# A change to a kernel

A Trainium2 kernel in Tile for eight cores. Each change is traced through the code before it is run; then its result is given, and at the end why.

## The inputs

From the reference program:

~~~python
kernel_name = 'mk_xattn_ffn_d1_seqx_r4_10a197'
~~~

The reference program's inputs, by name, type and shape, before any split over the cores:

~~~text
x: bfloat16 [16, 112, 256]
ctx_1024: bfloat16 [16, 375, 256]
L0_xattn_w_sim: bfloat16 [768]
L0_xattn_b_sim: bfloat16 [1]
L0_xattn_W_qv: bfloat16 [1024, 256]
L0_xattn_b_qv: bfloat16 [256]
L0_ffn_ln1_w: bfloat16 [4, 256]
L0_ffn_ln2_w: bfloat16 [4, 256]
L0_ffn_wq: bfloat16 [4, 256, 1024]
L0_ffn_wk: bfloat16 [4, 256, 256]
L0_ffn_wv: bfloat16 [4, 256, 256]
L0_ffn_wo: bfloat16 [4, 1024, 256]
L0_ffn_wr: bfloat16 [4, 256, 8]
L0_ffn_wg: bfloat16 [4, 8, 256, 512]
L0_ffn_wu: bfloat16 [4, 8, 256, 512]
L0_ffn_wd: bfloat16 [4, 8, 512, 256]
~~~

## The kernel

This version passes the check below.

~~~python
import numpy as np
import concourse.bass as bass
import concourse.tile as tile
from concourse import mybir
F32 = mybir.dt.float32
F16 = mybir.dt.float16
BF16 = mybir.dt.bfloat16
U32 = mybir.dt.uint32
I32 = mybir.dt.int32
OP = mybir.AluOpType
AF = mybir.ActivationFunctionType
AX = mybir.AxisListType
S = 112
D = 256
NB = 2
L = 4
E = 8
C = 64
LAG = 6
LIMIT = float(C)
CTX = 375
CT = 3
CP = 125
EPS = 1e-5
SHARD = ("core_a", "core_b", "hbm")
def input_shard_spec():
    return {"x": (SHARD, None, None), "ctx_1024": (SHARD, None, None)}
def _tables():
    r = np.arange(128) % 64
    a, b, c = r // 32, (r % 32) // 16, r % 16
    inv = (np.float32(1.0) / np.float32(10000.0) ** (np.arange(0, 64, 2, dtype=np.float32) / np.float32(64))).astype(np.float32)
    f = (np.arange(S, dtype=np.float32)[None, :] * inv[a * 16 + c][:, None]).astype(np.float32)
    cos = np.cos(f).astype(np.float32)
    sin = (np.sin(f) * np.where(b == 0, -1.0, 1.0)[:, None]).astype(np.float32)
    return np.concatenate([cos, sin, cos * np.float32(0.125), sin * np.float32(0.125)], axis=1)
class K:
    def __init__(self, tc, ins, outs):
        self.tc, self.nc, self.ins, self.outs = tc, tc.nc, ins, outs
    def focus(self, b):
        self.wk, self.sm, self.ps = self.ak[b], self.sa[b], self.pb[b]
        if self.mks:
            self.mk = self.mks[b]
    def ptile(self, shape, dt, name):
        return self.ps.tile(shape, dt, name=name, tag="p")
    def consts(self):
        nc, p, ins = self.nc, self.cp, self.ins
        self.mhalf = p.tile([128, 1], F32, name="mhalf")
        nc.gpsimd.memset(self.mhalf[:], -0.5)
        self.identf = p.tile([128, 128], F32, name="identf")
        self.identh = p.tile([128, 128], F16, name="identh")
        self.identb = p.tile([128, 128], BF16, name="identb")
        self.mask = p.tile([S, 4, S], BF16, name="mask")
        nc.gpsimd.memset(self.identf[:], 0.0)
        nc.gpsimd.affine_select(out=self.identf[:], in_=self.identf[:], compare_op=OP.not_equal, fill=1.0,
                                base=0, pattern=[[-1, 128]], channel_multiplier=1)
        nc.vector.tensor_copy(self.identh[:], self.identf[:])
        nc.vector.tensor_copy(self.identb[:], self.identf[:])
        nc.gpsimd.memset(self.mask[:], 0.0)
        nc.gpsimd.affine_select(out=self.mask[:], in_=self.mask[:], compare_op=OP.is_ge, fill=-1.0e9,
                                base=0, pattern=[[0, 4], [-1, S]], channel_multiplier=1)
        cs = nc.inline_tensor(_tables(), name="rope_cs")
        self.cs = p.tile([128, 4, S], F32, name="cs")
        nc.scalar.dma_start(self.cs[:], cs[:].rearrange("p (two s) -> p two s", two=4))
        self.one1 = p.tile([1, 1], F32, name="one1")
        nc.vector.memset(self.one1[:], 1.0)
        self.onesb = p.tile([1, S], BF16, name="onesb")
        nc.vector.memset(self.onesb[:], 1.0)
        self.onesh = p.tile([S, 1], F16, name="onesh")
        nc.vector.memset(self.onesh[:], 1.0)
        self.iota8 = p.tile([S, 8], F32, name="iota8")
        nc.gpsimd.iota(self.iota8[:], pattern=[[1, 8]], base=0, channel_multiplier=0,
                       allow_small_or_imprecise_dtypes=True)
        self.iota64 = p.tile([S, 1, C], F32, name="iota64")
        nc.gpsimd.iota(self.iota64[:], pattern=[[0, 1], [1, C]], base=1, channel_multiplier=0,
                       allow_small_or_imprecise_dtypes=True)
        self.utri = p.tile([S, S], F16, name="utri")
        nc.gpsimd.memset(self.utri[:], 1.0)
        nc.gpsimd.affine_select(out=self.utri[:], in_=self.utri[:], compare_op=OP.is_ge, fill=0.0,
                                base=0, pattern=[[1, S]], channel_multiplier=-1)
        self.cmax = [p.tile([S, E], F32, name=f"cmax{b}") for b in range(NB)]
        for b in range(NB):
            nc.vector.memset(self.cmax[b][:], 0.0)
        self.wrf = p.tile([128, L, 2, E], F32, name="wrf")
        rows = p.tile([22, 128], BF16, name="rows")
        nc.sync.dma_start(rows[0:6, :], ins["L0_xattn_w_sim"][:].rearrange("(r f) -> r f", f=128))
        nc.sync.dma_start(rows[6:14, :], ins["L0_ffn_ln1_w"][:].rearrange("l (k f) -> (l k) f", f=128))
        nc.sync.dma_start(rows[14:22, :], ins["L0_ffn_ln2_w"][:].rearrange("l (k f) -> (l k) f", f=128))
        ps = self.ptile([128, 512], BF16, "ps_rows")
        nc.tensor.transpose(ps[:, 0:22], rows[:, :], self.identb[0:22, 0:22])
        self.cols = p.tile([128, 22], F32, name="cols")
        nc.vector.tensor_copy(self.cols[:], ps[:, 0:22])
        self.bqv = p.tile([1, D], BF16, name="bqv")
        nc.sync.dma_start(self.bqv[:], ins["L0_xattn_b_qv"][:].rearrange("(o f) -> o f", o=1))
        bs = p.tile([1, 1], BF16, name="bs")
        nc.sync.dma_start(bs[:], ins["L0_xattn_b_sim"][:].rearrange("(o f) -> o f", o=1))
        self.bs = bs
        self.bsim = p.tile([1, 1], F32, name="bsim")
        self.wqv = self.wp.tile([128, 8, D], BF16, name="wqv", tag="wo")
        self.wr = p.tile([128, L, 2, E], BF16, name="wr")
    def late_loads(self):
        nc, ins = self.nc, self.ins
        nc.scalar.activation(self.bsim[:], self.bs[:], AF.Copy)
        nc.scalar.dma_start(self.wqv[:], ins["L0_xattn_W_qv"][:, :].rearrange("(k p) f -> p k f", p=128))
        nc.scalar.dma_start(self.wr[:], ins["L0_ffn_wr"][:, :, :].rearrange("l (k p) e -> p l k e", p=128))
        nc.gpsimd.tensor_tensor(self.wrf[:].rearrange("p l k e -> p (l k) e"),
                                self.wr[:].rearrange("p l k e -> p (l k) e"),
                                self.cols[:, 14:22].unsqueeze(2).to_broadcast([128, 2 * L, E]), OP.mult)
    def rsqrt(self, out, in_):
        self.nc.gpsimd.tensor_scalar(out, in_, EPS, None, OP.add)
        return self.nc.gpsimd.tensor_tensor(out, out, self.mhalf[0:S, :], OP.pow)
    def normalise(self, x, out):
        nc = self.nc
        st = self.sm.tile([S, 6], F32, name="bnst")
        mv = self.sm.tile([S, 2], F32, name="bnmv")
        rs = self.sm.tile([S, 1], F32, name="lnrs")
        nc.vector.bn_stats(st[:], x)
        nc.vector.bn_aggr(mv[:], st[:])
        self.lastpow = self.rsqrt(rs[:], mv[:, 1:2])
        nc.vector.tensor_scalar(out[:], x, mv[:, 0:1], rs[:], OP.subtract, OP.mult)
        return rs
    def layernorm(self, x, name):
        nc = self.nc
        e = self.xk.tile([S, D], F32, name=name)
        self.normalise(x, e)
        return e
    def transpose_f32(self, e):
        ps = self.ptile([128, 2, S], F32, "psT")
        for k in range(2):
            self.nc.tensor.transpose(ps[:, k, :], e[:, k * 128:(k + 1) * 128], self.identf[0:S, 0:S])
        return ps
    def xsplit(self, src, shape, name):
        return self.split(src, shape, name, pool=self.xk)
    def split(self, src, shape, name, pool_lo=False, pool=None, two=True):
        wk = pool or self.wk
        hi = wk.tile(shape, F16, name=name + "h")
        self.nc.scalar.activation(hi[:], src, AF.Copy)
        if not two:
            return (hi,)
        lo = wk.tile(shape, F16, name=name + "l")
        eng = self.nc.gpsimd if pool_lo else self.nc.vector
        eng.tensor_tensor(lo[:], src, hi[:], OP.subtract)
        return hi, lo
    def xattn_load(self, b):
        nc, ins = self.nc, self.ins
        x = self.wk.tile([S, D], BF16, name=f"x{b}", bufs=1)
        (nc.sync if b == 0 else nc.scalar).dma_start(x[:], ins["x"][b, :, :])
        ctx = self.wk.tile([CP, CT, D], BF16, name=f"ctx{b}", bufs=1)
        (nc.sync if b == 0 else nc.scalar).dma_start(ctx[:], ins["ctx_1024"][b, :, :].rearrange("(p t) d -> p t d", t=CT))
        return x, ctx
    def xattn(self, b, x, ctx):
        nc = self.nc
        self.focus(b)
        ctxT = self.xk.tile([128, 2, CT, CP], BF16, name="ctxT")
        for k in range(2):
            ps = self.ptile([128, CT, 128], BF16, "psc")
            for t in range(CT):
                nc.tensor.transpose(ps[:, t, 0:CP], ctx[:, t, k * 128:(k + 1) * 128], self.identb[0:CP, 0:CP])
            nc.scalar.activation(ctxT[:, k, :, :], ps[:, :, 0:CP], AF.Copy)
        e = self.es[b]
        ps = self.transpose_f32(e)
        ew = self.xk.tile([128, 2, S], F32, name="ew")
        for k in range(2):
            nc.vector.tensor_scalar(ew[:, k, :], ps[:, k, :], self.cols[:, 4 + k:5 + k], self.cols[:, 2 + k:3 + k],
                                    OP.mult, OP.add)
        eT = self.xk.tile([128, 2, S], F32, name="eT")
        nc.scalar.activation(eT[:], ps[:], AF.Copy)
        wh, wl = self.xsplit(ew[:], [128, 2, S], "ew")
        sim = self.ptile([S, CT * CP], F32, "sim")
        n = 0
        for k in range(2):
            for op in (wh, wl):
                nc.tensor.matmul(sim[:], op[:, k, :], ctxT[:, k, :, :].rearrange("p t c -> p (t c)"),
                                 start=(n == 0), stop=(n == 3))
                n += 1
        pst = self.ptile([128, 512], F32, "pst")
        for k in range(2):
            nc.tensor.matmul(pst[0:S, 0:1], eT[:, k, :], self.cols[:, k:k + 1], start=(k == 0), stop=(k == 1))
        ew1 = self.sm.tile([S, 1], F32, name="ew1")
        nc.vector.tensor_copy(ew1[:], pst[0:S, 0:1])
        negm = self.sm.tile([S, 1], F32, name="xnegm")
        nc.vector.tensor_reduce(negm[:], sim[:], AX.X, OP.max, negate=True)
        p = self.xk.tile([S, CT * CP], F32, name="xp")
        ssum = self.sm.tile([S, 1], F32, name="xsum")
        nc.scalar.activation(p[:], sim[:], AF.Exp, bias=negm[:], accum_out=ssum[:])
        m = self.sm.tile([S, 1], F32, name="xm")
        nc.vector.tensor_sub(m[:], ew1[:], negm[:])
        nc.vector.reciprocal(ssum[:], ssum[:])
        pn = self.xk.tile([S, CT * CP], F16, name="xpn")
        nc.vector.tensor_scalar(pn[:], p[:], ssum[:], None, OP.mult)
        pst2 = self.ptile([128, 512], F32, "pst2")
        nc.tensor.matmul(pst2[0:1, 0:S], m[:], self.identf[0:S, 0:S], start=True, stop=True)
        row = self.sm.tile([1, S], F32, name="xrow")
        nc.vector.tensor_scalar(row[:], pst2[0:1, 0:S], self.bsim[:], None, OP.add)
        nrm = self.sm.tile([1, 1], F32, name="xnrm")
        nc.vector.tensor_reduce(nrm[:], row[:], AX.X, OP.max, negate=True)
        brow = self.sm.tile([1, S], F32, name="xbrow")
        bsum = self.sm.tile([1, 1], F32, name="xbsum")
        nc.scalar.activation(brow[:], row[:], AF.Exp, bias=nrm[:], accum_out=bsum[:])
        ps = self.ptile([CP, CT, S], F16, "psp")
        for t in range(CT):
            nc.tensor.transpose(ps[:, t, :], pn[:, t * CP:(t + 1) * CP], self.identh[0:S, 0:S])
        pT = self.xk.tile([CP, CT, S], F16, name="xpT")
        nc.vector.tensor_copy(pT[:], ps[:])
        hq = self.ptile([128, 2, S], F32, "hq")
        for k in range(2):
            for t in range(CT):
                nc.tensor.matmul(hq[:, k, :], ctx[:, t, k * 128:(k + 1) * 128], pT[:, t, :],
                                 start=(t == 0), stop=(t == CT - 1))
        nc.vector.reciprocal(bsum[:], bsum[:])
        nc.vector.tensor_scalar(brow[:], brow[:], bsum[:], None, OP.mult)
        pst3 = self.ptile([128, 512], F32, "pst3")
        nc.tensor.matmul(pst3[0:S, 0:1], brow[:], self.one1[:], start=True, stop=True)
        bcol = self.sm.tile([S, 1], F32, name="xbcol")
        nc.vector.tensor_copy(bcol[:], pst3[0:S, 0:1])
        pst4 = self.ptile([128, 512], F32, "pst4")
        for k in range(2):
            nc.tensor.matmul(pst4[:, k:k + 1], e[:, k * 128:(k + 1) * 128], bcol[:], start=True, stop=True)
        eh, el = self.xsplit(eT[:], [128, 2, S], "e")
        hqh, hql = self.xsplit(hq[:], [128, 2, S], "hq")
        ehq = self.xk.tile([128, 2, S], F32, name="ehq")
        nc.vector.tensor_tensor(ehq[:], eT[:], hq[:], OP.mult)
        ehqh, ehql = self.xsplit(ehq[:], [128, 2, S], "ehq")
        hc = self.sm.tile([128, 2], F32, name="xhc")
        nc.vector.tensor_copy(hc[:], pst4[:, 0:2])
        ehc = self.xk.tile([128, 2, S], F32, name="ehc")
        for k in range(2):
            nc.vector.tensor_scalar(ehc[:, k, :], eT[:, k, :], hc[:, k:k + 1], None, OP.mult)
        ehch, ehcl = self.xsplit(ehc[:], [128, 2, S], "ehc")
        po = self.ptile([S, D], F32, "xpo")
        nc.tensor.matmul(po[:], self.onesb[:], self.bqv[:], start=True, stop=False)
        feats = [(0, eh, el), (1, hqh, hql), (3, ehch, ehcl), (2, ehqh, ehql)]
        n = 0
        for i, *f in feats:
            for j in range(2):
                for k in range(2):
                    n += 1
                    nc.tensor.matmul(po[:], f[j][:, k, :], self.wqv[:, 2 * i + k, :], start=False, stop=(n == 16))
        x1 = self.rp.tile([S, D], F32, name=f"x1_{b}")
        nc.vector.tensor_tensor(x1[:], po[:], x[:], OP.add)
        X = self.rp.tile([S, D], F32, name=f"X_{b}", bufs=2)
        rs = self.normalise(x1[:], X)
        ms = self.sm.tile([S, 1], F32, name="ms0")
        nc.vector.tensor_tensor(ms[:], rs[:], rs[:], OP.mult)
        nc.vector.tensor_scalar(ms[:], ms[:], -EPS, 1.0, OP.mult, OP.add)
        self.rsqrt(ms[:], ms[:])
        self.ms0[b] = ms
        return x1, X
    def load_attn_w(self, l, after=None):
        nc, ins = self.nc, self.ins
        w = {}
        wq0 = self.wp.tile([128, 2, 1024], BF16, name="wq0", bufs=1)
        nc.sync.dma_start(wq0[:], ins["L0_ffn_wq"][l, :, :].rearrange("(k p) f -> p k f", p=128))
        wk0 = self.wp.tile([128, 2, 256], BF16, name="wk0", bufs=1)
        nc.sync.dma_start(wk0[:], ins["L0_ffn_wk"][l, :, :].rearrange("(k p) f -> p k f", p=128))
        wv = self.wp.tile([128, 2, 256], BF16, name="wv")
        nc.sync.dma_start(wv[:], ins["L0_ffn_wv"][l, :, :].rearrange("(k p) f -> p k f", p=128))
        wo = self.wp.tile([128, 8, 256], BF16, name="wo")
        src = ins["L0_ffn_wo"][l, :, :].rearrange("(p h i d) f -> h d p i f", p=2, h=2, i=4)
        for h in range(2):
            for pr in range(2):
                nc.sync.dma_start(wo[h * 64:(h + 1) * 64, 4 * pr:4 * pr + 4, :], src[h, :, pr, :, :])
        wqk = self.wp.tile([128, 2, 10, 128], BF16, name="wqk")
        for k in range(2):
            for pr in range(2):
                for h in range(2):
                    s4 = wq0[:, k, (2 * pr + h) * 256:(2 * pr + h + 1) * 256].rearrange(
                        "p (i b a c) -> p i a b c", i=4, b=2, a=2, c=16)
                    for a in range(2):
                        cpy = nc.gpsimd.tensor_copy(
                            wqk[:, k, 4 * pr:4 * pr + 4, h * 64 + a * 32:h * 64 + a * 32 + 32].rearrange(
                                "p i (b c) -> p i b c", b=2), s4[:, :, a, :, :])
                        if after is not None:
                            self.tc.add_manual_dep(cpy.ins, after.ins.name, mybir.DependencyInfo(
                                mybir.DependencyClass.NoSync, mybir.DependencyReason.DATA), reason="order")
            for h in range(2):
                s4 = wk0[:, k, :].rearrange("p (g h b a c) -> p h a g b c", g=2, h=2, b=2, a=2, c=16)
                for a in range(2):
                    cpy = nc.gpsimd.tensor_copy(
                        wqk[:, k, 8:10, h * 64 + a * 32:h * 64 + a * 32 + 32].rearrange("p g (b c) -> p g b c", b=2),
                        s4[:, h, a, :, :, :])
                    if after is not None:
                        self.tc.add_manual_dep(cpy.ins, after.ins.name, mybir.DependencyInfo(
                            mybir.DependencyClass.NoSync, mybir.DependencyReason.DATA), reason="order")
        return dict(wqk=wqk, wv=wv, wo=wo)
    def load_moe_w(self, l):
        nc, ins = self.nc, self.ins
        out = []
        for e in range(E):
            wg = self.wp.tile([128, 2, 512], BF16, name="wg", bufs=9)
            nc.sync.dma_start(wg[:], ins["L0_ffn_wg"][l, e, :, :].rearrange("(k p) f -> p k f", p=128))
            wu = self.wp.tile([128, 2, 512], BF16, name="wu", bufs=9)
            nc.sync.dma_start(wu[:], ins["L0_ffn_wu"][l, e, :, :].rearrange("(k p) f -> p k f", p=128))
            wd = self.wp.tile([128, 4, 256], BF16, name="wd", bufs=9)
            nc.sync.dma_start(wd[:], ins["L0_ffn_wd"][l, e, :, :].rearrange("(k p) f -> p k f", p=128))
            out.append((wg, wu, wd))
        return out
    def rms_n(self, X, ms=None):
        nc = self.nc
        if ms is not None:
            xn = self.wk.tile([S, D], F32, name="xn")
            nc.vector.tensor_scalar(xn[:], X[:], ms[:], None, OP.mult)
            return xn
        junk = self.wk.tile([S, D], F32, name="junk", bufs=1)
        ms = self.sm.tile([S, 1], F32, name="ms")
        nc.scalar.activation(junk[:], X[:], AF.Square, scale=1.0 / 16.0, accum_out=ms[:])
        self.rsqrt(ms[:], ms[:])
        self.rs = ms
        xn = self.wk.tile([S, D], F32, name="xn")
        nc.vector.tensor_scalar(xn[:], X[:], ms[:], None, OP.mult)
        return xn
    def rms_T(self, X, wcol, two=True, ms=None):
        nc = self.nc
        ps = self.transpose_f32(self.rms_n(X, ms))
        hi = self.wk.tile([128, 2, S], F16, name="hh", bufs=2)
        lo = self.wk.tile([128, 2, S], F16, name="hl", bufs=2) if two else None
        for k in range(2):
            w = self.cols[:, wcol + k:wcol + k + 1]
            nc.scalar.activation(hi[:, k, :], ps[:, k, :], AF.Copy, scale=w)
            if two:
                nc.vector.scalar_tensor_tensor(lo[:, k, :], ps[:, k, :], w, hi[:, k, :], OP.mult, OP.subtract)
        return (hi, lo) if two else (hi,)
    def attn(self, b, l, X, w, ms=None):
        nc = self.nc
        self.focus(b)
        full = l < 2
        hs = self.rms_T(X, 6 + 2 * l, full, ms)
        nh = len(hs)
        qk = self.wk.tile([128, 10, S], F32 if full else F16, name="qk")
        def rope(j0, nj):
            ps = self.ptile([128, 4, S], F32, "psq")
            for j in range(nj):
                n = 0
                for k in range(2):
                    for op in hs:
                        nc.tensor.matmul(ps[:, j, :], w["wqk"][:, k, j0 + j, :], op[:, k, :], start=(n == 0),
                                         stop=(n == 2 * nh - 1))
                        n += 1
            c0 = 2 if j0 == 8 else 0
            dst = self.wk.tile([128, 4, S], F32, name="rope")[:, 0:nj, :]
            fin = qk[:, j0:j0 + nj, :]
            rot = self.wk.tile([128, 4, S], F32, name="rot")
            nc.vector.stream_shuffle(rot[:, 0:nj, :], ps[:, 0:nj, :], [i ^ 16 for i in range(32)])
            nc.vector.tensor_tensor(dst, ps[:, 0:nj, :], self.cs[:, c0:c0 + 1, :].to_broadcast([128, nj, S]), OP.mult)
            nc.vector.tensor_tensor(rot[:, 0:nj, :], rot[:, 0:nj, :], self.cs[:, c0 + 1:c0 + 2, :].to_broadcast([128, nj, S]), OP.mult)
            nc.vector.tensor_tensor(fin, dst, rot[:, 0:nj, :], OP.add)
        def vproj():
            vps = self.ptile([S, D], F32, "vps")
            n = 0
            for k in range(2):
                for op in hs:
                    nc.tensor.matmul(vps[:], op[:, k, :], w["wv"][:, k, :], start=(n == 0), stop=(n == 2 * nh - 1))
                    n += 1
            vs = self.split(vps[:], [S, D], "v", two=l < 2)
            return vs
        pT = self.pT[b]
        o32 = self.wk.tile([S, 16, 64], F32, name="o32", bufs=1)
        def scores(pr):
            tiles = [self.ptile([S, 4, S], F32, "pss") for h in range(2)]
            for ps in tiles:
                nc.tensor.matmul(ps[:], self.identb[0:S, 0:S], self.mask[:], start=True, stop=False)
            for i in range(4):
                for h, ps in enumerate(tiles):
                    nc.tensor.matmul(ps[:, i, :], qk[h * 64:h * 64 + 64, 4 * pr + i, :], qk[h * 64:h * 64 + 64, 8 + pr, :],
                                     start=False, stop=(i == 3))
            res = []
            for ps in tiles:
                negm = self.sm.tile([S, 4], F32, name="negm", bufs=4)
                nc.vector.tensor_reduce(negm[:], ps[:], AX.X, OP.max, negate=True)
                res.append((ps, negm))
            return res
        def exps(pr, res):
            p = self.wk.tile([S, 2, 4, S], F16, name="p", bufs=2)
            psum = self.sm.tile([S, 8], F32, name="psum")
            for h in range(2):
                ps, negm = res[h]
                for i in range(4):
                    nc.scalar.activation(p[:, h, i, :], ps[:, i, :], AF.Exp, bias=negm[:, i:i + 1],
                                         accum_out=psum[:, 4 * h + i:4 * h + i + 1])
            return p, psum
        def p_T(pr, p):
            ps = self.ptile([S, 8, S], F16, "pspt")
            for i in range(8):
                nc.tensor.transpose(ps[:, i, :], p[:, i // 4, i % 4, :], self.identh[0:S, 0:S])
            nc.scalar.activation(pT[:, 8 * pr:8 * pr + 8, 0:S], ps[:], AF.Copy)
        def av_out(pr, psum):
            av = self.ptile([128, 8, 64], F32, "av")
            for i in range(8):
                hd = 8 * pr + i
                g = 2 * pr + i // 4
                for j, v in enumerate(vs):
                    nc.tensor.matmul(av[:, i, :], pT[:, hd, :], v[:, g * 64:g * 64 + 64], start=(j == 0),
                                     stop=(j == len(vs) - 1))
            rs = self.sm.tile([S, 8], F32, name="avr")
            nc.vector.reciprocal(rs[:], psum[:])
            dst = o32[:, 8 * pr:8 * pr + 8, :].rearrange("p (i h) d -> p h i d", h=2)
            nc.vector.tensor_tensor(dst, av[0:S, :, :].rearrange("p (h i) d -> p h i d", h=2),
                                    rs[:].rearrange("p (h i) -> p h i", h=2).unsqueeze(3).to_broadcast([S, 2, 4, 64]), OP.mult)
        def o_T(pr):
            ps = self.ptile([128, 4, S], F32, "pso")
            for i in range(4):
                hd = 8 * pr + 2 * i
                nc.tensor.transpose(ps[:, i, :], o32[:, hd:hd + 2, :].rearrange("p h d -> p (h d)"), self.identf[0:S, 0:S])
            oT.append(self.split(ps[:], [128, 4, S], "oT", two=l < 2))
        oT = []
        yield
        rope(8, 2)
        yield
        rope(0, 4)
        yield
        p0, sum0 = exps(0, scores(0))
        yield
        rope(4, 4)
        yield
        vs = vproj()
        r1 = scores(1)
        yield
        p_T(0, p0)
        p1, sum1 = exps(1, r1)
        yield
        av_out(0, sum0)
        yield
        o_T(0)
        p_T(1, p1)
        yield
        av_out(1, sum1)
        yield
        o_T(1)
        po = self.ptile([S, D], F32, "po")
        for j in range(8):
            for t, o in enumerate(oT[j // 4]):
                nc.tensor.matmul(po[:], o[:, j % 4, :], w["wo"][:, j, :], start=(j == 0 and t == 0),
                                 stop=(j == 7 and t == len(oT[0]) - 1))
        Y = self.rp.tile([S, D], F32, name=f"Y_{b}", bufs=2)
        nc.vector.tensor_tensor(Y[:], po[:], X[:], OP.add)
        nc.vector.tensor_scalar(Y[:], Y[:], -100.0, 100.0, OP.max, OP.min)
        return Y
    def route(self, l, X):
        nc = self.nc
        ps = self.ptile([128, 512], F32, "psM")
        for k in range(2):
            nc.tensor.transpose(ps[:, k * S:(k + 1) * S], X[:, k * 128:(k + 1) * 128], self.identf[0:S, 0:S])
        xT = self.wk.tile([128, 2 * S], F32, name="xT")
        nc.scalar.activation(xT[:], ps[:, 0:2 * S], AF.Copy)
        xn = self.rms_n(X)
        pl = ps[0:S, 2 * S:2 * S + E]
        for k in range(2):
            nc.tensor.matmul(pl, xT[:, k * S:(k + 1) * S], self.wrf[:, l, k, :], start=(k == 0), stop=(k == 1))
        mx = self.sm.tile([S, 8], F32, name="mx")
        nc.vector.max(mx[:], pl)
        ix = self.sm.tile([S, 8], U32, name="ix")
        nc.vector.max_index(ix[:], mx[:], pl)
        d = self.sm.tile([S, 1], F32, name="d")
        nc.vector.tensor_sub(d[:], mx[:, 1:2], mx[:, 0:1])
        e2 = self.sm.tile([S, 1], F32, name="e2")
        nc.scalar.activation(e2[:], d[:], AF.Exp, scale=self.rs[:])
        oh = self.sm.tile([S, 2, E], F32, name="oh")
        nc.vector.tensor_tensor(oh[:], self.iota8[:].unsqueeze(1).to_broadcast([S, 2, E]),
                                ix[:, 0:2].unsqueeze(2).to_broadcast([S, 2, E]), OP.is_equal)
        m = self.sm.tile([S, E], F16, name="m")
        nc.vector.tensor_tensor(m[:], oh[:, 0, :], oh[:, 1, :], OP.add)
        return xn, ps, oh, m, e2
    def gates(self, oh, e2):
        nc = self.nc
        w1 = self.sm.tile([S, 1], F32, name="w1")
        nc.vector.tensor_scalar(w1[:], e2[:], 2.0, 2.0, OP.mult, OP.add)
        nc.vector.reciprocal(w1[:], w1[:])
        w2 = self.sm.tile([S, 1], F32, name="w2")
        nc.vector.tensor_mul(w2[:], w1[:], e2[:])
        comb = self.sm.tile([S, E], F32, name="comb")
        nc.vector.tensor_scalar(comb[:], oh[:, 0, :], w1[:], None, OP.mult)
        nc.vector.scalar_tensor_tensor(comb[:], oh[:, 1, :], w2[:], comb[:], OP.mult, OP.add)
        return comb
    def moe(self, b, l, X, w):
        nc = self.nc
        self.focus(b)
        full = l < 2
        xn, ps, oh, m, e2 = self.route(l, X)
        yield
        xs = [self.mk.tile([S, D], F16, name="xh")]
        nc.scalar.activation(xs[0][:], xn[:], AF.Copy)
        if full:
            xs.append(self.mk.tile([S, D], F16, name="xl"))
            nc.vector.tensor_tensor(xs[1][:], xn[:], xs[0][:], OP.subtract)
        rk = ps[0:S, 256:256 + E]
        nc.tensor.matmul(rk, self.utri[:], m[:], start=True, stop=True)
        s1 = self.sm.tile([S, E], F32, name="s1")
        nc.vector.tensor_tensor(s1[:], rk, m[:], OP.mult)
        nc.vector.tensor_tensor(self.cmax[b][:], self.cmax[b][:], rk, OP.max)
        G = self.mk.tile([S, E, C], F16, name="G")
        nc.vector.tensor_tensor(G[:], self.iota64[:].to_broadcast([S, E, C]),
                                s1[:].unsqueeze(2).to_broadcast([S, E, C]), OP.is_equal)
        yield
        xg = [self.mk.tile([128, 2, E * C], F16, name="xg%d" % j, bufs=1) for j in range(len(xs))]
        for k in range(2):
            pg = self.ptile([128, E * C], F32, "psg")
            for j, x in enumerate(xs):
                nc.tensor.matmul(pg[:], x[:, k * 128:(k + 1) * 128], G[:].rearrange("p e c -> p (e c)"), start=(j == 0),
                                 stop=(j == len(xs) - 1))
            wc = self.cols[:, 14 + 2 * l + k:15 + 2 * l + k]
            if full or k == 0:
                nc.scalar.activation(xg[0][:, k, :], pg[:], AF.Copy, scale=wc)
            else:
                nc.vector.tensor_scalar(xg[0][:, k, :], pg[:], wc, None, OP.mult)
            if full:
                nc.vector.scalar_tensor_tensor(xg[1][:, k, :], pg[:], wc, xg[0][:, k, :], OP.mult, OP.subtract)
            yield
        comb = self.gates(oh, e2)
        wdt = F32 if full else F16
        Gw = self.mk.tile([S, E, C], wdt, name="Gw" if full else "Gwh", tag="Gw", bufs=1)
        nc.gpsimd.tensor_tensor(Gw[:], G[:], comb[:].unsqueeze(2).to_broadcast([S, E, C]), OP.mult)
        GwT = self.mk.tile([128, 4, S], wdt, name="GwT" if full else "GwTh", tag="GwT", bufs=1)
        def weights_T():
            pw = self.ptile([128, 4, S], wdt, "psw")
            idt = self.identf if full else self.identh
            for q in range(4):
                nc.tensor.transpose(pw[:, q, :], Gw[:, 2 * q:2 * q + 2, :].rearrange("p e c -> p (e c)"), idt[0:S, 0:S])
            nc.scalar.activation(GwT[:], pw[:], AF.Copy)
        def up(e):
            gu = self.ptile([128, 2, 4, C], F32, "gu")
            for i in range(2):
                for f in range(4):
                    n = 0
                    for k in range(2):
                        for x in xg:
                            nc.tensor.matmul(gu[:, i, f, :], w[e][i][:, k, f * 128:(f + 1) * 128],
                                             x[:, k, e * C:(e + 1) * C], start=(n == 0), stop=(n == 2 * len(xg) - 1))
                            n += 1
            t = self.mk.tile([128, 4, C], F32, name="t", bufs=2)
            nc.scalar.activation(t[:], gu[:, 0, :, :], AF.Tanh, scale=0.5)
            nc.vector.scalar_tensor_tensor(t[:], t[:], 1.0, gu[:, 0, :, :], OP.add, OP.mult)
            h1 = self.mk.tile([128, 4, C], F16, name="mh", bufs=4)
            hf = self.mk.tile([128, 4, C], F32, name="hf", bufs=2)
            if full:
                nc.vector.tensor_tensor(hf[:], t[:], gu[:, 1, :, :], OP.mult)
                nc.scalar.activation(h1[:], hf[:], AF.Copy)
                h2 = self.mk.tile([128, 4, C], F16, name="ml", bufs=4)
                nc.gpsimd.tensor_tensor(h2[:], hf[:], h1[:], OP.subtract)
                return h1, h2
            nc.scalar.activation(hf[:], gu[:, 1, :, :], AF.Copy)
            nc.gpsimd.tensor_tensor(h1[:], t[:], hf[:], OP.mult)
            return (h1,)
        ysb = self.mk.tile([128, 4, D], wdt, name="ysb" if full else "ysbh", tag="Gw", bufs=1)
        def down(q, hs):
            y = self.ptile([128, D], F32, "y")
            n, nn = 0, 4 * len(hs[0])
            for f in range(4):
                for i in range(len(hs[0])):
                    for j in range(2):
                        nc.tensor.matmul(y[j * C:(j + 1) * C, :], hs[j][i][:, f, :], w[2 * q + j][2][:, f, :],
                                         start=(n == 0), stop=(n == nn - 1))
                    n += 1
            nc.scalar.activation(ysb[:, q, :], y[:], AF.Copy)
        h = {}
        for q in range(4):
            for j in range(2):
                h[2 * q + j] = up(2 * q + j)
                yield
            if q == 0:
                weights_T()
            else:
                down(q - 1, [h[2 * q - 2], h[2 * q - 1]])
        po = self.ptile([S, D], F32, "mo")
        for q in range(4):
            if q == 3:
                down(3, [h[6], h[7]])
            nc.tensor.matmul(po[:], GwT[:, q, :], ysb[:, q, :], start=(q == 0), stop=(q == 3))
        Y = self.rp.tile([S, D], F32, name=f"X_{b}", bufs=2)
        nc.vector.tensor_tensor(Y[:], po[:], X[:], OP.add)
        nc.vector.tensor_scalar(Y[:], Y[:], -100.0, 100.0, OP.max, OP.min)
        return Y
    def run(self):
        tc, nc = self.tc, self.nc
        self.mks = None
        self.ms0 = {}
        with tc.sbuf_pool(name="cp", bufs=1) as self.cp, tc.sbuf_pool(name="wp", bufs=2) as self.wp, \
                tc.sbuf_pool(name="ak0", bufs=1) as ak0, tc.sbuf_pool(name="ak1", bufs=1) as ak1, \
                tc.sbuf_pool(name="sa0", bufs=2) as sa0, tc.sbuf_pool(name="sa1", bufs=2) as sa1, \
                tc.sbuf_pool(name="rp", bufs=1) as self.rp, tc.psum_pool(name="pb0", bufs=4) as pb0, \
                tc.psum_pool(name="pb1", bufs=4) as pb1:
            self.ak, self.sa, self.pb = [ak0, ak1], [sa0, sa1], [pb0, pb1]
            x1, X = {}, {}
            with tc.sbuf_pool(name="xk", bufs=2) as self.xk:
                self.focus(0)
                xin = [self.xattn_load(b) for b in range(NB)]
                self.consts()
                self.pT = []
                for b in range(NB):
                    t = self.cp.tile([S, 16, 128], F16, name=f"pT{b}")
                    nc.vector.memset(t[:, :, S:128], 0.0)
                    self.pT.append(t)
                self.es = []
                for b in range(NB):
                    self.focus(b)
                    self.es.append(self.layernorm(xin[b][0][:], "e"))
                self.aw = {0: self.load_attn_w(0, self.lastpow)}
                self.late_loads()
                self.mw = {0: self.load_moe_w(0)}
                for b in range(NB):
                    self.focus(b)
                    x1[b], X[b] = self.xattn(b, *xin[b])
            with tc.tile_pool(name="mk0", bufs=1, reuse_waits="tile") as mk0, \
                    tc.tile_pool(name="mk1", bufs=1, reuse_waits="tile") as mk1:
                self.mks = [mk0, mk1]
                X = self.merge([self.chain(b, X[b]) for b in range(NB)], LAG)
                self.finish(self.guard(x1, X))
    def guard(self, x1, X):
        tc, nc = self.tc, self.nc
        self.focus(1)
        cm = self.sm.tile([S, E], F32, name="cm")
        nc.vector.tensor_tensor(cm[:], self.cmax[0][:], self.cmax[1][:], OP.max)
        ps = self.ptile([128, 512], F32, "pscm")
        nc.tensor.matmul(ps[0:1, 0:E], self.identf[0:S, S - 1:S], cm[:], start=True, stop=True)
        fm = self.sm.tile([1, 1], F32, name="fm")
        nc.vector.tensor_reduce(fm[:], ps[0:1, 0:E], AX.X, OP.max)
        fi = self.sm.tile([1, 1], I32, name="fi")
        nc.vector.tensor_scalar(fi[:], fm[:], LIMIT, None, OP.is_gt)
        mine = []
        for b in range(NB):
            mine.append(self.cp.tile([S, D], BF16, name=f"mine{b}"))
            nc.vector.tensor_tensor(mine[b][:], x1[b][:], X[b][:], OP.add)
        over = nc.values_load(fi[0:1, 0:1], min_val=0, max_val=1)
        with tc.If(over > 0, preferred_fallthrough_block=False):
            Z = {}
            for b in range(NB):
                self.focus(b)
                Z[b] = self.rp.tile([S, D], F32, name=f"Z_{b}", tag=f"Z_{b}", bufs=2)
                self.normalise(x1[b][:], Z[b])
            for l in range(L):
                aw, mw = self.load_attn_w(l), self.load_moe_w(l)
                for b in range(NB):
                    self.focus(b)
                    Z[b] = self.drain(self.attn(b, l, Z[b], aw))
                    Z[b] = self.moe_dense(b, l, Z[b], mw)
            for b in range(NB):
                nc.vector.tensor_tensor(mine[b][:], x1[b][:], Z[b][:], OP.add)
        return mine
    def drain(self, g):
        while True:
            try:
                next(g)
            except StopIteration as r:
                return r.value
    def moe_dense(self, b, l, X, w):
        nc = self.nc
        nh = 2 if l < 2 else 1
        g = self.route(l, X)
        _, _, oh, _, e2 = g
        comb = self.gates(oh, e2)
        hl = self.rms_T(X, 14 + 2 * l, nh == 2)
        acc = X
        for e in range(E):
            wg, wu, wd = w[e]
            y = self.ptile([S, D], F32, "dy")
            for c in range(2):
                gu = self.ptile([128, 2, 2, S], F32, "dgu")
                for i, wt in ((0, wg), (1, wu)):
                    for f in range(2):
                        ff = 2 * c + f
                        n = 0
                        for k in range(2):
                            for op in hl:
                                nc.tensor.matmul(gu[:, i, f, :], wt[:, k, ff * 128:(ff + 1) * 128], op[:, k, :],
                                                 start=(n == 0), stop=(n == 2 * nh - 1))
                                n += 1
                t = self.mk.tile([128, 2, S], F32, name="dt", tag="t", bufs=2)
                nc.scalar.activation(t[:], gu[:, 0, :, :], AF.Tanh, scale=0.5)
                nc.vector.scalar_tensor_tensor(t[:], t[:], 1.0, gu[:, 0, :, :], OP.add, OP.mult)
                hf = self.mk.tile([128, 2, S], F32, name="dhf", tag="hf", bufs=2)
                nc.vector.tensor_tensor(hf[:], t[:], gu[:, 1, :, :], OP.mult)
                hs = [self.mk.tile([128, 2, S], F16, name="dh1", tag="mh", bufs=4)]
                nc.scalar.activation(hs[0][:], hf[:], AF.Copy)
                if nh == 2:
                    hs.append(self.mk.tile([128, 2, S], F16, name="dh2", tag="ml", bufs=4))
                    nc.vector.tensor_tensor(hs[1][:], hf[:], hs[0][:], OP.subtract)
                for f in range(2):
                    for i, op in enumerate(hs):
                        nc.tensor.matmul(y[:], op[:, f, :], wd[:, 2 * c + f, :], start=(c == 0 and f == 0 and i == 0),
                                         stop=(c == 1 and f == 1 and i == nh - 1))
            nacc = self.rp.tile([S, D], F32, name=f"Z_{b}", tag=f"Z_{b}", bufs=2)
            nc.vector.scalar_tensor_tensor(nacc[:], y[:], comb[:, e:e + 1], acc[:], OP.mult, OP.add)
            acc = nacc
        Y = self.rp.tile([S, D], F32, name=f"Z_{b}", tag=f"Z_{b}", bufs=2)
        nc.vector.tensor_scalar(Y[:], acc[:], -100.0, 100.0, OP.max, OP.min)
        return Y
    def chain(self, b, X):
        for l in range(L):
            if b == 0 and l + 1 < L:
                self.aw[l + 1] = self.load_attn_w(l + 1)
                self.mw[l + 1] = self.load_moe_w(l + 1)
            X = yield from self.attn(b, l, X, self.aw[l], self.ms0[b] if l == 0 else None)
            yield
            X = yield from self.moe(b, l, X, self.mw[l])
            yield
        return X
    def merge(self, gens, lag):
        out, step = {}, 0
        while len(out) < len(gens):
            for b, g in enumerate(gens):
                if b in out or step < b * lag:
                    continue
                self.focus(b)
                try:
                    next(g)
                except StopIteration as r:
                    out[b] = r.value
            step += 1
        return out
    def finish(self, mine):
        tc, nc = self.tc, self.nc
        every = []
        for b in range(NB):
            every.append(self.wp.tile([S, 8, D], BF16, name=f"every{b}", tag="wo"))
        with tc.collective(replica_groups=[list(range(8))], shared_outs=[t[:] for t in every], sems=2) as cc:
            for b in range(NB):
                cc.remote_dma_broadcast_einops(every[b][:], mine[b][:], remote_sem=cc.sems[b], repeat="R p f -> S p R f")
            for b in range(NB):
                cc.wait_inc(cc.sems[b], 16, acquire=[every[b][:]])
        for b in range(NB):
            (nc.sync, nc.scalar)[b].dma_start(
                self.outs[0][:, :, :].rearrange("(r b) s d -> b s r d", b=NB)[b, :, :, :], every[b][:])
def kernel(tc, ins, outs):
    K(tc, ins, outs).run()
~~~

## The check

Each version is built for the chip and then run in the instruction-level simulator with its race detector on. The run must end, and the outputs must be finite and agree with the reference within bounds. A version can fail by a data race, a semaphore race, a deadlock, NaN or inf, wrong values, a read of memory that it has not written, or a refusal by the build. The simulator fills memory that was never written with NaN and refuses most reads of bytes that still belong to an earlier tile. Tile gives a tile its slot at its first write; tiles of one tag take their slots in the order in which the code first writes them, while other ready work may be reordered; a deadlock over slots is found when the kernel is built.

## Change 1, to the kernel above

~~~diff
--- before.py
+++ after.py
@@ -33,6 +33,15 @@
     cos = np.cos(f).astype(np.float32)
     sin = (np.sin(f) * np.where(b == 0, -1.0, 1.0)[:, None]).astype(np.float32)
     return np.concatenate([cos, sin, cos * np.float32(0.125), sin * np.float32(0.125)], axis=1)
+def _mask_tables():
+    import ml_dtypes
+    p = np.arange(128)
+    out = []
+    for r in (p, (p + 64) % 128):
+        ident = (r[:, None] == np.arange(S)[None, :]).astype(np.float32)
+        mask = np.where(np.arange(S)[None, :] > r[:, None], np.float32(-1.0e9), np.float32(0.0))
+        out += [ident] + [mask] * 4
+    return np.concatenate(out, axis=1).astype(ml_dtypes.bfloat16)
 class K:
     def __init__(self, tc, ins, outs):
         self.tc, self.nc, self.ins, self.outs = tc, tc.nc, ins, outs
@@ -49,18 +58,17 @@
         self.identf = p.tile([128, 128], F32, name="identf")
         self.identh = p.tile([128, 128], F16, name="identh")
         self.identb = p.tile([128, 128], BF16, name="identb")
-        self.mask = p.tile([S, 4, S], BF16, name="mask")
         nc.gpsimd.memset(self.identf[:], 0.0)
         nc.gpsimd.affine_select(out=self.identf[:], in_=self.identf[:], compare_op=OP.not_equal, fill=1.0,
                                 base=0, pattern=[[-1, 128]], channel_multiplier=1)
         nc.vector.tensor_copy(self.identh[:], self.identf[:])
         nc.vector.tensor_copy(self.identb[:], self.identf[:])
-        nc.gpsimd.memset(self.mask[:], 0.0)
-        nc.gpsimd.affine_select(out=self.mask[:], in_=self.mask[:], compare_op=OP.is_ge, fill=-1.0e9,
-                                base=0, pattern=[[0, 4], [-1, S]], channel_multiplier=1)
         cs = nc.inline_tensor(_tables(), name="rope_cs")
         self.cs = p.tile([128, 4, S], F32, name="cs")
         nc.scalar.dma_start(self.cs[:], cs[:].rearrange("p (two s) -> p two s", two=4))
+        mt = nc.inline_tensor(_mask_tables(), name="mask_tab")
+        self.mt = p.tile([128, 2, 5, S], BF16, name="mt")
+        nc.scalar.dma_start(self.mt[:], mt[:].rearrange("p (h i s) -> p h i s", h=2, i=5))
         self.one1 = p.tile([1, 1], F32, name="one1")
         nc.vector.memset(self.one1[:], 1.0)
         self.onesb = p.tile([1, S], BF16, name="onesb")
@@ -356,8 +364,12 @@
         o32 = self.wk.tile([S, 16, 64], F32, name="o32", bufs=1)
         def scores(pr):
             tiles = [self.ptile([S, 4, S], F32, "pss") for h in range(2)]
-            for ps in tiles:
-                nc.tensor.matmul(ps[:], self.identb[0:S, 0:S], self.mask[:], start=True, stop=False)
+            for h, ps in enumerate(tiles):
+                r = slice(64 * h, 64 * h + 64)
+                nc.tensor.matmul(ps[:], self.mt[r, h, 0, :], self.mt[r, h, 1:5, :], start=True, stop=False)
+            for h, ps in enumerate(tiles):
+                r = slice(64 - 64 * h, 112 - 64 * h)
+                nc.tensor.matmul(ps[:, :, 64:S], self.mt[r, h, 0, :], self.mt[r, h, 1:5, 64:S], start=False, stop=False)
             for i in range(4):
                 for h, ps in enumerate(tiles):
                     nc.tensor.matmul(ps[:, i, :], qk[h * 64:h * 64 + 64, 4 * pr + i, :], qk[h * 64:h * 64 + 64, 8 + pr, :],
~~~

### Trace

1. The diff, hunk by hunk.
 - `_mask_tables()` is new: 128 rows, and for each of two row maps one 112-column identity plus four copies of a 112-column mask, in bf16.
 - `consts` drops `self.mask` and its two gpsimd instructions. It adds the SBUF tile `mt` [128, 2, 5, 112] in `cp` and one load on the scalar queue.
 - `scores` replaces one K=112 mask matmul per PSUM tile with two. The first reads 64 partitions, the second 48 partitions and writes columns 64 to 111. Both touch the two `pss` tiles (tag "p", one bank each). The score matmuls that follow are unchanged.

2. Table contents. The width is 2 × (112 + 4 × 112) = 1120, which matches `"p (h i s) -> p h i s", h=2, i=5` with s = 112. Map 0 is r = p and map 1 is r = (p + 64) % 128. The mask is -1e9 where s > r. The removed `affine_select` kept 0 where p - s >= 0 and filled -1e9 elsewhere, so row r has the same meaning.

3. Does each pair of matmuls rebuild the whole mask?
 - h=0, first: partitions 0..63 hold r = 0..63. Output rows 0..63 get their mask and rows 64..111 get 0, over all 448 columns.
 - h=0, second: `slice(64, 112)` holds r = 64..111 and adds to columns s = 64..111. Rows 64..111 have no masked s below 64, so nothing is missing.
 - h=1, first: `slice(64, 128)` under map 1 holds r = 0..63.
 - h=1, second: `slice(0, 48)` holds r = 64..111.
 Products are 0 or -1e9, all finite. The arithmetic closes.

4. Accumulation flags. The first matmul has `start=True` and writes the full 112 × 448 fp32 area (1792 bytes, one bank), so all its columns get their bits set on all four quadrants. The second has `start=False` on a subset of columns and adds. The score matmuls add next. No second `start=True` falls into an open group, so if the writes land one after another the values are right.

5. Who writes `mt` before its first read? `nc.scalar.dma_start(self.mt[:], ...)` fills all 128 partitions in `consts`, and Tile puts the wait before the first matmul. The identity is bf16 with bf16 moving data, and both operands of each matmul start at the same partition, 0 or 64. No use of the name `self.mask` remains in the code. `identb` still serves the transposes. This closes.

6. Space, because the pools are large. Bytes per partition with 32-byte padding:
 - `cp` 16480, with `mt` 2240 in place of 896
 - `wp` 80896
 - `ak0` and `ak1` 50688 together
 - `sa0` and `sa1` 7360
 - `rp` 14336
 - `mk0` and `mk1` 40448, which exceeds the earlier `xk` at 27072
 The total is 210208 against about 212992 (208 KiB). The growth of 1344 bytes leaves 2784. The sum fits.

7. Row tiles. Name the banks A (h=0) and B (h=1) and list the PE stream in code order:
 - M1: partitions 0..63 → A, N=448
 - M2: partitions 64..127 → B, N=448
 - M3: partitions 64..111 → A, N=192
 - M4: partitions 0..47 → B, N=192
 - M5: score i=0, h=0, partitions 0..63 → A, N=112
 - M6: score i=0, h=1, partitions 64..127 → B, N=112
 Before the change, the mask matmul used K=112 and so occupied both row halves. After it, A was written only from rows 0..63 and B only from rows 64..127. Now A receives the lower tile, then the upper, then the lower again, and B the reverse.

8. Is anything ordering M1 against M3? The Trainium skill's PSUM page says different row tiles may not access one PSUM bank at the same time, that the ISA does not prevent it, and that software must synchronize them. It also reports a collision error, or silently wrong sums, for two such writes in one bank × quadrant. M1 and M3 both write output partitions 0..111 of A, so they share all four quadrants. Tile gives two TensorE instructions queue order only, and that is stated to suffice except across row tiles. No semaphore stands between M1 and M3, M2 and M4, M3 and M5, or M4 and M6.

9. Could the order of the loops still save it? M3 shares its row tile with M2, so M3 streams behind M2. The TensorE page states that matmuls start and complete in program order, so M1 would end no later than M2. In the exact order M1, M2, M3 the stream of M3 then begins about when M1 has finished. The same argument covers M4 behind M1 and M3. Two loops rather than one, plus the swapped table for h=1, fit that intent.

10. That argument needs M2 between M1 and M3, so does anything hold it there? M1 and M3 touch tile A, while M2 touches tile B. M3 has no data dependency on M2. B gets its slot at M2, from a four-slot tag shared with `psq`, `vps`, `pspt`, `av` and others. If A's slot is free while B's is still being read, M1 can go out and M3 is ready before M2, and Tile may reorder ready work. M1 then M3 back to back is a lower and an upper row tile into one bank, free to overlap: the page gives starts about 4 ns apart for differing row groups, while M1 streams 448 columns. Even in code order, no semaphore or data dependency expresses the separation; it rests on pipeline timing alone.

11. Later trips. Score matmuls i=1..3 keep A on rows 0..63 and B on rows 64..127, so the last change of row half within a bank falls at M5 and M6, though M3 and M4 stand unordered against these later score matmuls too. `scores` runs for pr=0 and pr=1, four layers and two batches, so the crossing occurs 16 times on the main path. `stop=(i == 3)` and the reduce that follows are unchanged, and Tile waits on the last matmul before VectorE reads.

12. Weighing. Values, coverage, flags, writers and space all close. What remains is M1/M3, M2/M4, M3/M5 and M4/M6, and M3 and M4 against the later score matmuls of their bank: writes from different row tiles into the same bank and quadrants, ordered by queue position only. A detector that tracks row tiles meets this at the first `scores(0)`. The one doubt is whether in-order matmul completion, with M2 and M4 in between, is counted as enough order. The forecast is a PSUM bank conflict reported as a data race.

Verdict before the run: it fails with a data race (chance of passing: 33 in 100).

### Result

The version failed with a data race.

~~~text
concourse.bass_interp.WorkerRaceCondition: Worker process crashed during simulation: 1 (exit code 1), 2 (exit code 1), 3 (exit code 1), 4 (exit code 1), 5 (exit code 1), 6 (exit code 1), 7 (exit code 1), 8 (exit code 1)
Worker 1 raised bass_rust.PsumBankConflict: PSUM bank conflict (core 0): PE WRITE(pss_694) and the earlier PE WRITE(pss_694) both use PSUM bank 1, partitions 0-31, and nothing orders them: the earlier instruction is PE instruction #170 and engine PE is only synchronized with PE instructions through #164. PSUM collision: two Tensor Engine matmuls from different row tiles (stationary operands at SBUF partitions 0 and 64, tiling mode 64x128) write the same PSUM bank quadrant (partitions 0-111 and 0-111) without ordering. The PE array runs different row tiles of one tiling mode concurrently; on tr [cut]
Prior Instruction I-696 :  PE Matmult out=[dt.float32@pss_694_set:[[448, 112], [1, 448]]] in=[dt.bfloat16@mt_145_set+112:[[1120, 64], [1, 448]], dt.bfloat16@mt_145_set:[[1120, 64], [1, 112]]] start_tensor_calc=True stop_tensor_calc=False tile_size=(64, 128) tile_position=(0, 0) ldweights=False  layer=timed_kernel
Current Instruction I-698 :  PE Matmult out=[dt.float32@pss_694_set+64:[[448, 112], [112, 4], [1, 48]]] in=[dt.bfloat16@mt_145_set+71856:[[1120, 48], [112, 4], [1, 48]], dt.bfloat16@mt_145_set+71680:[[1120, 48], [1, 112]]] start_tensor_calc=False stop_tensor_calc=False tile_size=(64, 128) tile_position=(64, 0) ldweights=False  layer=timed_kernel
Prior Instruction Traceback:
File "kernel.py", line 734, in kernel
K(tc, ins, outs).run()
File "kernel.py", line 616, in run
X = self.merge([self.chain(b, X[b]) for b in range(NB)], LAG)
File "kernel.py", line 715, in merge
next(g)
~~~

## Trying a fix

Step 8 found this fault: I-696 is M1 (`mt` partition 0) and I-698 is M3 (partition 64), both writing `pss_694`, bank 1, unordered. The repair can keep each bank in one row tile; table `1 - h` already holds r = 64..111 at partition 64 * h.

~~~diff
--- before.py
+++ after.py
@@ -369,6 +369,6 @@
                 nc.tensor.matmul(ps[:], self.mt[r, h, 0, :], self.mt[r, h, 1:5, :], start=True, stop=False)
             for h, ps in enumerate(tiles):
-                r = slice(64 - 64 * h, 112 - 64 * h)
-                nc.tensor.matmul(ps[:, :, 64:S], self.mt[r, h, 0, :], self.mt[r, h, 1:5, 64:S], start=False, stop=False)
+                r = slice(64 * h, 64 * h + 48)
+                nc.tensor.matmul(ps[:, :, 64:S], self.mt[r, 1 - h, 0, :], self.mt[r, 1 - h, 1:5, 64:S], start=False, stop=False)
             for i in range(4):
                 for h, ps in enumerate(tiles):
~~~

Bank A is then written only from row tile 0 and bank B only from row tile 64, through the masks and all score matmuls, so queue order suffices. For h=0 the second matmul reads map 1 at partitions 0..47, for h=1 map 0 at 64..111; both hold r = 64..111. The mask values, flags and the space total do not change. The remaining risk is a second fault that this stop hid, perhaps in space or slots, and it looks small. Chance of passing: 92 in 100.

The patched version passed the check.

The run confirms that keeping each tile's mask and score matmuls on one row half clears the conflict; the patched version was not run on a chip. The patch cures the fault. Both halves of the split mask stay, and the A and B matmuls still alternate between row halves. It gives up only the use of both row halves for one tile's own mask matmuls, whose unordered writes to one bank were the fault. The code shows no other place to mend.

## Why change 1 failed

The deciding rule is in the Trainium skill's PSUM page and in the message alike: different row tiles of one tiling mode may not write one bank quadrant without ordering, and queue order does not supply it. The kernel before the change used one K=112 mask matmul per tile, and its score matmuls kept each bank on one half.

For a chip, the PSUM page measures error 1004 or silently wrong sums for such writes. But one matmul of the other tile lies between these two in the code's order, and the TensorE page has matmuls complete in program order, so actual overlap here is unsettled.

The trace in hindsight. Steps 7 and 8 decided it, and both hold. The message answers the doubt of steps 9 and 12 only in part: for M1 and M3, in-order completion is not counted as order. It leaves step 10's reordering idea open: it prints no PE number for I-698, so it does not show whether M2 ran between the two. Other pairs, such as M2/M4, M3/M5 and M4/M6, were not reported, as the run stopped at the first. The patched version puts each tile's writes on one row half, so they go too. Step 6's pool totals were not rechecked; the patched version has the same allocations, and it passed.

To carry over. When a matmul that accumulates into a PSUM tile is split by contraction rows, check that no two writes to that bank quadrant come from different row tiles of one tiling mode, unless a wait or an explicit drain separates them; queue order on TensorE does not.
